# A change to a kernel

A Trainium2 kernel in Tile for eight cores. Each change is traced through the code before it is run; then its result is given, and at the end why.

## The inputs

From the reference program:

~~~python
kernel_name = 'mk_adj_resnorm_d1_adj_r2_5f6a17'
_drawn_inputs = setup_float32
def setup_float32(seed: int=0):
    np.random.seed(seed)
    _w = jnp.asarray
    def _rec_inputs():
        import jax
        import jax.numpy as jnp
        _gk = jax.random.key(0)
        x = -9.806e-05 + 1 * jax.random.normal(jax.random.fold_in(_gk, 1), (2048, 128), jnp.float32)
        _a = jax.random.bernoulli(jax.random.fold_in(_gk, 2), 0.00195312, (2048, 2048))
        _a = jnp.logical_or(_a, jnp.swapaxes(_a, -1, -2))
        _a = jnp.logical_or(_a, jnp.eye(2048, dtype=bool))
        _af = _a.astype(jnp.float32)
        _af = _af * jax.random.uniform(jax.random.fold_in(_gk, 3), (2048, 2048), jnp.float32, 0.05, 1)
        adj = _af
        return (x, adj)
    x, adj = _rec_inputs()
    def _L0_gnn_setup():
        import jax, jax.numpy as jnp
        import numpy as np
        N_NODE = 2048
        N_FEA_IN = 128
        N_FEA_OUT = 128
        key = jax.random.key(0)
        k_x, k_a, k_w, k_att = jax.random.split(key, 4)
        stdv_w = 1.0 / np.sqrt(N_FEA_OUT)
        stdv_a = 1.0 / np.sqrt(2 * N_FEA_OUT)
        X = jax.random.normal(k_x, (N_NODE, N_FEA_IN), dtype=jnp.float32)
        A = jax.random.uniform(k_a, (N_NODE, N_NODE), dtype=jnp.float32)
        W = jax.random.uniform(k_w, (N_FEA_IN, N_FEA_OUT), minval=-stdv_w, maxval=stdv_w, dtype=jnp.float32)
        a = jax.random.uniform(k_att, (1, 2 * N_FEA_OUT), minval=-stdv_a, maxval=stdv_a, dtype=jnp.float32)
        return {'X': X, 'A': A, 'W': W, 'a': a}
    _L0_gnn_all = _L0_gnn_setup()
    _L0_gnn_in = {k: v for k, v in _L0_gnn_all.items() if k in ('W', 'a')}
    del _L0_gnn_all
    return {'x': x, 'adj': adj, 'L0_gnn_W': _L0_gnn_in['W'], 'L0_gnn_a': _L0_gnn_in['a']}
def setup_float32(seed=0):
    import zlib
    import numpy as np
    out = dict(_drawn_inputs(seed))
    spreads = {}
    factors = {}
    for name, (base, spread) in spreads.items():
        noise = np.random.default_rng([zlib.crc32(name.encode()), seed]).standard_normal(out[name].shape)
        drawn = base * np.exp(spread * noise) if base else spread * noise
        out[name] = jnp.asarray(drawn.astype(out[name].dtype))
    for name, factor in factors.items():
        out[name] = (out[name] * factor).astype(out[name].dtype)
    return out
def setup_inputs():
    return {k: jnp.asarray(v).astype(jnp.bfloat16) for k, v in setup_float32(0).items()}
~~~

## The kernel

This version passes the check below.

~~~python
from concourse import mybir
from concourse.masks import make_identity
F32 = mybir.dt.float32
BF16 = mybir.dt.bfloat16
ALU = mybir.AluOpType
ACT = mybir.ActivationFunctionType
ENG = mybir.EngineType
N, F, P, C = 2048, 128, 128, 8
FH = F // 2
NT = N // P
R = N // C
GROUP = [list(range(8))]
def input_shard_spec():
    return {"adj": (("core_a", "core_b", "hbm"), None), "x": (("core_a", "core_b", "hbm"), None)}
def kernel(tc, ins, outs):
    nc = tc.nc
    x, adj, w, a = ins["x"], ins["adj"], ins["L0_gnn_W"], ins["L0_gnn_a"]
    out = outs[0]
    with (
        tc.sbuf_pool(name="const", bufs=1) as cp,
        tc.sbuf_pool(name="work", bufs=3) as wp,
        tc.sbuf_pool(name="att", bufs=10) as ap,
        tc.psum_pool(name="pb", bufs=7) as pb,
        tc.psum_pool(name="pT", bufs=1) as pT,
    ):
        nc.scalar.preload_act_table_set("natural_log_exp_and_others")
        ident = cp.tile([P, P], BF16, name="ident")
        make_identity(nc, ident[:])
        ones = cp.tile([P, P], BF16, name="ones")
        nc.gpsimd.memset(ones[:], 1.0)
        tiny = cp.tile([P, 1], F32, name="tiny")
        nc.gpsimd.memset(tiny[:], 6e-20)
        cen = cp.tile([P, F], BF16, name="cen")
        nc.gpsimd.tensor_scalar(cen[:], ident[:], 1.0 / F, None, op0=ALU.subtract)
        warm = cp.tile([P, 512], BF16, name="warm")
        nc.vector.memset(warm[:], 1.0)
        v_own = cp.tile([P, 2, P], BF16, name="v_own")
        f_own = cp.tile([P, 2, 3], F32, name="f_own")
        w_sb = cp.tile([P, F], BF16, name="w_sb")
        a_sb = cp.tile([P, 2 * F], BF16, name="a_sb")
        a_rows = [cp.tile([P, N], BF16, name=f"a_rows{h}") for h in range(2)]
        xo = cp.tile([P, 2, F], BF16, name="xo")
        av = adj[:, :].rearrange("(p h) k -> p h k", h=2)
        nc.sync.dma_start(out=w_sb[:], in_=w[:, :])
        nc.sync.dma_start(out=xo[:], in_=x[:, :].rearrange("(p h) f -> p h f", h=2))
        nc.sync.dma_start(out=a_sb[:], in_=a[0:1, :].broadcast_to([P, 2 * F]))
        for c in range(0, N, 1024):
            nc.sync.dma_start(out=a_rows[0][:, c:c + 1024], in_=av[:, 0, c:c + 1024])
        nc.sync.dma_start(out=a_rows[1][:, 0:1024], in_=av[:, 1, 0:1024])
        wa = cp.tile([P, 2], BF16, name="wa")
        scr = cp.tile([P, 2, F], BF16, name="scr")
        xoT = cp.tile([P, 2, P], BF16, name="xoT")
        v_all = cp.tile([P, 2 * C, P], BF16, name="v_all")
        f_all = cp.tile([P, C, 6], F32, name="f_all")
        ub = cp.tile([P, 2, P], BF16, name="ub")
        xwo = cp.tile([P, 2, F], BF16, name="xwo")
        xst = cp.tile([P, 2, 6], F32, name="xst")
        xmv = cp.tile([P, 2, 2], F32, name="xmv")
        xw = cp.tile([P, C, 2 * F], BF16, name="xw")
        aT = cp.tile([P, 2, NT, P], BF16, name="aT")
        g = cp.tile([P, NT, N], BF16, name="g")
        gt = [cp.tile([P, NT, P], BF16, name=f"gt{h}") for h in range(2)]
        tall0 = [cp.tile([P, C, FH], BF16, name=f"tall0{c}") for c in range(2)]
        tall1 = [cp.tile([P, C, FH], BF16, name=f"tall1{c}") for c in range(2)]
        every = cp.tile([P, C, 2 * F], BF16, name="every")
        def fac(t, c):
            return f_all[:, t % C, 3 * (t // C) + c:3 * (t // C) + c + 1]
        def heat(n, width=512):
            dummy = pb.tile([P, 512], F32, name="bank")
            for _ in range(n):
                nc.tensor.matmul(dummy[:, 0:width], lhsT=warm[:, 0:P], rhs=warm[:, 0:width], start=True, stop=True)
        def wa_half(i):
            sl = slice(F, 2 * F) if i == 0 else slice(0, F)
            nc.vector.scalar_tensor_tensor(
                out=scr[:, i, :], in0=w_sb[:], scalar=1.0, in1=a_sb[:, sl],
                op0=ALU.mult, op1=ALU.mult, accum_out=wa[:, i:i + 1])
        def a_col(h, t):
            hh, r = divmod(t, C)
            return a_rows[h][:, R * r + hh:R * r + hh + 2 * P - 1:2]
        def load_aT(h, q, eng):
            tp = pb.tile([P, 2, 2, P], BF16, name="bank")
            r0 = 2 * q
            for hh in range(2):
                for r in range(2):
                    nc.tensor.transpose(tp[:, hh, r, :], a_col(h, C * hh + r0 + r), ident[:])
            dst = aT[:, h].rearrange("p (hh r) i -> p hh r i", hh=2)[:, :, r0:r0 + 2, :]
            nc.vector.tensor_copy(dst, tp[:]) if eng == 0 else nc.scalar.copy(dst, tp[:])
        def g_part(k, lo, hi, cols=slice(0, P)):
            nc.vector.tensor_scalar(g[:, k, P * lo:P * hi].rearrange("p (t c) -> p t c", c=P)[:, :, cols], v_all[:, lo:hi, cols],
                                    fac(k, 0), fac(k, 1), op0=ALU.mult, op1=ALU.max)
        def att(at, nps, gts):
            n, m = at.shape[1], at.shape[2]
            sq = wp.tile([P, 4, P], F32, name="sq")[:, 0:n, 0:m]
            nc.scalar.activation(sq, nps, ACT.Abs)
            nc.scalar.activation(sq, sq, ACT.Ln, bias=tiny[:])
            e = wp.tile([P, 4, P], BF16, name="e")[:, 0:n, 0:m]
            nc.scalar.activation(e, sq, ACT.Exp, scale=-2.0)
            gn = wp.tile([P, 4, P], BF16, name="gn")[:, 0:n, 0:m]
            nc.vector.tensor_tensor(gn, nps, gts, op=ALU.mult)
            nc.vector.tensor_tensor(at, gn, e, op=ALU.mult)
        def att_tile(n):
            return ap.tile([P, 4, P], BF16, name="at")[:, 0:n, :]
        T_ps = [None, None]
        def add_T(h, j0, n, at):
            for jj in range(n):
                j = j0 + jj
                hh, r = divmod(j, C)
                nc.tensor.matmul(T_ps[h][:], lhsT=at[:, jj, :], rhs=xw[:, r, hh * F:hh * F + F], start=(j == 0), stop=(j == NT - 1))
        def num1(j0, n, parts=1):
            at = att_tile(n)
            w = P // parts
            for lo in range(0, P, w):
                nps = pb.tile([P, 4, P], F32, name="bank")[:, 0:n, 0:w]
                for jj in range(n):
                    j = j0 + jj
                    for k in range(NT):
                        nc.tensor.matmul(nps[:, jj, :], lhsT=g[:, k, j * P:(j + 1) * P], rhs=aT[:, 1, k, lo:lo + w],
                                         start=(k == 0), stop=(k == NT - 1))
                att(at[:, :, lo:lo + w], nps, gt[1][:, j0:j0 + n, lo:lo + w])
            return at
        with (
            tc.collective(replica_groups=GROUP, shared_outs=[v_all[:], f_all[:], xw[:], tall0[0][:], tall0[1][:], tall1[0][:], tall1[1][:], every[:]], sems=14) as cc,
            tc.manual_schedule(engines={ENG.PE, ENG.Pool}),
        ):
            done, *free = cc.sems
            sems = iter(free)
            sent = []
            def send(*pairs):
                sem = next(sems)
                inc = sum(cc.remote_dma_broadcast_einops(dst, src, remote_sem=sem, repeat="R p f -> S p R f", local_sem=done) for dst, src in pairs)
                sent.extend(src for _, src in pairs)
                cc.wait_inc(sem, inc, acquire=[dst for dst, _ in pairs])
            with tc.manual_schedule(engines={ENG.DVE, ENG.Activation}):
                heat(4)
                for h in range(2):
                    tp = pb.tile([P, P], BF16, name="bank")
                    nc.tensor.transpose(tp[:], xo[:, h, :], ident[:])
                    nc.vector.tensor_copy(xoT[:, h, :], tp[:]) if h == 0 else nc.scalar.copy(xoT[:, h, :], tp[:])
                wa_half(1)
                wa_half(0)
                heat(1)
                v_ps = [pb.tile([P, P], F32, name="bank") for _ in range(2)]
                s_ps = pb.tile([P, 2, 2], F32, name="bank")
                for h in range(2):
                    nc.tensor.matmul(v_ps[h][:], lhsT=wa[:, 1:2].broadcast_to([P, P]), rhs=xoT[:, h, :], start=True, stop=True)
                for h in range(2):
                    nc.tensor.matmul(s_ps[:, h, :], lhsT=xoT[:, h, :], rhs=wa[:], start=True, stop=True)
                nc.scalar.activation(v_own[:, 0, :], v_ps[0][:], ACT.Exp, scale=0.99)
                for c, by in [(0, 1.0), (1, 0.01)]:
                    nc.scalar.activation(f_own[:, 0, c:c + 1], s_ps[:, 0, 0:1], ACT.Exp, scale=by)
                nc.scalar.activation(v_own[:, 1, :], v_ps[1][:], ACT.Exp, scale=0.99)
                f_flat = f_own[:].rearrange("p h c -> p (h c)")
                send((v_all[:, 0:C, 0:P // 2], v_own[:, 0, 0:P // 2]))
                send((f_all[:, :, 0:2], f_flat[:, 0:2]))
                send((v_all[:, 0:C, P // 2:P], v_own[:, 0, P // 2:P]))
                send((v_all[:, C:2 * C, :], v_own[:, 1, :]))
                for h, c, by in [(0, 2, 0.99), (1, 0, 1.0), (1, 1, 0.01), (1, 2, 0.99)]:
                    nc.scalar.activation(f_own[:, h, c:c + 1], s_ps[:, h, c // 2:c // 2 + 1], ACT.Exp, scale=by)
                send((f_all[:, :, 2:6], f_flat[:, 2:6]))
                nc.scalar.dma_start(out=a_rows[1][:, 1024:2048], in_=av[:, 1, 1024:2048])
                u_ps = pb.tile([P, 2, P], F32, name="bank")
                nc.tensor.matmul(u_ps[:].rearrange("p h f -> p (h f)"), lhsT=wa[:, 0:1].broadcast_to([P, P]), rhs=xoT[:].rearrange("p h f -> p (h f)"), start=True, stop=True)
                nc.scalar.activation(ub[:], u_ps[:], ACT.Exp, scale=0.99)
                load_aT(0, 0, 0)
                load_aT(0, 1, 1)
                xw_ps = pb.tile([P, 2, F], F32, name="bank")
                for h in range(2):
                    nc.tensor.matmul(xw_ps[:, h, :], lhsT=xoT[:, h, :], rhs=w_sb[:], start=True, stop=True)
                load_aT(0, 2, 1)
                load_aT(0, 3, 1)
                load_aT(1, 0, 1)
                load_aT(1, 1, 1)
                for half in (slice(0, P // 2), slice(P // 2, P)):
                    g_part(0, 0, C, half)
                g_part(1, 0, C)
                for k in range(2):
                    g_part(k, C, 2 * C)
            for h in range(2):
                for j in range(NT):
                    nc.gpsimd.tensor_scalar(gt[h][:, j, :], ub[:, h, :], fac(j, 2), 1.0, op0=ALU.mult, op1=ALU.max)
            with tc.manual_schedule(engines={ENG.DVE}):
                nps0 = [pb.tile([P, 4, P], F32, name="bank") for _ in range(4)]
                def num0(k, js):
                    for j in js:
                        nc.tensor.matmul(nps0[j // 4][:, j % 4, :], lhsT=g[:, k, j * P:(j + 1) * P], rhs=aT[:, 0, k, :],
                                         start=(k == 0 and j % 4 == 0), stop=(k == NT - 1), skip_group_check=True)
                for lo in (0, C):
                    for k in range(2):
                        num0(k, range(lo, lo + C))
                for k in range(2, NT):
                    g_part(k, 0, NT)
                    if k in (7, 9):
                        h = k // 8
                        nc.vector.bn_stats(xst[:, h, :], xw_ps[:, h, :])
                        nc.vector.bn_aggr(xmv[:, h, :], xst[:, h, :])
                        nc.vector.tensor_scalar(xwo[:, h, :], xw_ps[:, h, :], xmv[:, h, 0:1], None, op0=ALU.subtract)
                    if k == 9:
                        send((xw[:], xwo[:].rearrange("p h f -> p (h f)")))
                    if k in (2, 3):
                        load_aT(1, k, 1)
                    num0(k, range(NT))
            def add_H(m, h, c, rs=range(C)):
                for r in rs:
                    nc.tensor.matmul(H[m][:, c * FH:c * FH + FH], lhsT=aT[:, m, C * h + r, :], rhs=(tall0, tall1)[h][c][:, r, :],
                                     start=False, stop=(h == 1 and r == C - 1), skip_group_check=True)
            T_ps[0] = pT.tile([P, F], F32, name="T")
            a0 = [att_tile(4) for _ in range(4)]
            for q in range(4):
                att(a0[q], nps0[q][:], gt[0][:, 4 * q:4 * q + 4, :])
            b0 = num1(0, 4)
            b1 = num1(4, 4)
            b2 = num1(8, 4)
            b3 = num1(12, 2)
            b4 = num1(14, 1)
            b5 = num1(15, 1)
            with tc.manual_schedule(engines={ENG.Activation}):
                for q in range(4):
                    add_T(0, 4 * q, 4, a0[q])
                for c in range(2):
                    tm0 = cp.tile([P, FH], BF16, name=f"tm0{c}")
                    nc.scalar.activation(tm0[:], T_ps[0][:, c * FH:c * FH + FH], ACT.Copy, scale=f_own[:, 0, 1:2])
                    send((tall0[c][:], tm0[:]))
                nc.scalar.preload_act_table_set("abs_reciprocal_sqrt_and_small")
                T_ps[1] = pb.tile([P, F], F32, name="bank")
                add_T(1, 0, 4, b0)
                add_T(1, 4, 4, b1)
                add_T(1, 8, 4, b2)
                add_T(1, 12, 2, b3)
                add_T(1, 14, 1, b4)
                add_T(1, 15, 1, b5)
                for c in range(2):
                    tm1 = cp.tile([P, FH], BF16, name=f"tm1{c}")
                    nc.vector.tensor_scalar(tm1[:], T_ps[1][:, c * FH:c * FH + FH], f_own[:, 1, 1:2], None, op0=ALU.mult)
                    send((tall1[c][:], tm1[:]))
                H = [pb.tile([P, F + 1], F32, name="bank") for _ in range(2)]
                for m in range(2):
                    nc.vector.memset(H[m][:, F:F + 1], (F * 1e-5) ** 0.5)
                heat(1)
                for m in range(2):
                    nc.tensor.matmul(H[m][:, 0:F], lhsT=xoT[:, m, :], rhs=cen[:], start=True, stop=False, skip_group_check=True)
                for c in range(2):
                    add_H(0, 0, c)
                    add_H(1, 0, c)
                add_H(0, 1, 0)
                add_H(1, 1, 0, range(3))
                add_H(0, 1, 1)
                add_H(1, 1, 0, range(3, C))
                add_H(1, 1, 1)
                ss = cp.tile([P, 2], F32, name="ss")
                rs = cp.tile([P, 2], F32, name="rs")
                sq = cp.tile([P, 2, F + 1], BF16, name="sq_h")
                ob = [cp.tile([P, F], BF16, name=f"ob{h}") for h in range(2)]
                for h in range(2):
                    nc.scalar.activation(sq[:, h, :], H[h][:], ACT.Square, accum_out=ss[:, h:h + 1])
                    nc.scalar.activation(rs[:, h:h + 1], ss[:, h:h + 1], ACT.Abs_reciprocal_sqrt, scale=1.0 / F)
                    nc.vector.tensor_scalar(ob[h][:], H[h][:, 0:F], rs[:, h:h + 1], None, op0=ALU.mult)
            cuts = [slice(0, 32), slice(32, 80), slice(80, P)]
            send((every[0:80, :, 0:F], ob[0][0:80, :]), (every[cuts[0], :, F:2 * F], ob[1][cuts[0], :]))
            send((every[cuts[1], :, F:2 * F], ob[1][cuts[1], :]))
            send((every[cuts[2], :, 0:F], ob[0][cuts[2], :]), (every[cuts[2], :, F:2 * F], ob[1][cuts[2], :]))
            cc.wait_inc(done, len(sent) * nc.gpsimd.remote_dma_broadcast_local_sem_inc, acquire_for_writing=sent, block_collective=True)
        for src in (w_sb, a_sb, xo, *a_rows, v_all, f_all, xw, *tall0, *tall1):
            nc.sync.keepalive_nop([nc.sync.lower_ap(src[:])])
        ov = out[:, :].rearrange("(r p h) f -> p r (h f)", p=P, h=2)
        for cut in cuts:
            nc.sync.dma_start(out=ov[cut], in_=every[cut])
        nc.sync.keepalive_nop([nc.sync.lower_ap(every[:])])
~~~

## The check

Each version is built for the chip and then run in the instruction-level simulator with its race detector on. The run must end, and the outputs must be finite and agree with the reference within bounds. A version can fail by a data race, a semaphore race, a deadlock, NaN or inf, wrong values, a read of memory that it has not written, or a refusal by the build. The simulator fills memory that was never written with NaN and refuses most reads of bytes that still belong to an earlier tile. Tile gives a tile its slot at its first write; tiles of one tag take their slots in the order in which the code first writes them, while other ready work may be reordered; a deadlock over slots is found when the kernel is built.

## Change 1, to the kernel above

~~~diff
--- before.py
+++ after.py
@@ -40,7 +40,7 @@
         a_sb = cp.tile([P, 2 * F], BF16, name="a_sb")
         a_rows = [cp.tile([P, N], BF16, name=f"a_rows{h}") for h in range(2)]
         xo = cp.tile([P, 2, F], BF16, name="xo")
-        av = adj[:, :].rearrange("(p h) k -> p h k", h=2)
+        av = adj[:, :].rearrange("(h p) k -> p h k", h=2)
         nc.sync.dma_start(out=w_sb[:], in_=w[:, :])
         nc.sync.dma_start(out=xo[:], in_=x[:, :].rearrange("(p h) f -> p h f", h=2))
         nc.sync.dma_start(out=a_sb[:], in_=a[0:1, :].broadcast_to([P, 2 * F]))
@@ -50,6 +50,7 @@
         wa = cp.tile([P, 2], BF16, name="wa")
         scr = cp.tile([P, 2, F], BF16, name="scr")
         xoT = cp.tile([P, 2, P], BF16, name="xoT")
+        xcol = xoT[:].rearrange("f c q -> f q c")
         v_all = cp.tile([P, 2 * C, P], BF16, name="v_all")
         f_all = cp.tile([P, C, 6], F32, name="f_all")
         ub = cp.tile([P, 2, P], BF16, name="ub")
@@ -62,7 +63,7 @@
         gt = [cp.tile([P, NT, P], BF16, name=f"gt{h}") for h in range(2)]
         tall0 = [cp.tile([P, C, FH], BF16, name=f"tall0{c}") for c in range(2)]
         tall1 = [cp.tile([P, C, FH], BF16, name=f"tall1{c}") for c in range(2)]
-        every = cp.tile([P, C, 2 * F], BF16, name="every")
+        every = cp.tile([P, C, 2, F], BF16, name="every")
         def fac(t, c):
             return f_all[:, t % C, 3 * (t // C) + c:3 * (t // C) + c + 1]
         def heat(n, width=512):
@@ -76,7 +77,7 @@
                 op0=ALU.mult, op1=ALU.mult, accum_out=wa[:, i:i + 1])
         def a_col(h, t):
             hh, r = divmod(t, C)
-            return a_rows[h][:, R * r + hh:R * r + hh + 2 * P - 1:2]
+            return a_rows[h][:, R * r + P * hh:R * r + P * hh + P]
         def load_aT(h, q, eng):
             tp = pb.tile([P, 2, 2, P], BF16, name="bank")
             r0 = 2 * q
@@ -125,9 +126,9 @@
             done, *free = cc.sems
             sems = iter(free)
             sent = []
-            def send(*pairs):
+            def send(*pairs, of="R p f", to="S p R f"):
                 sem = next(sems)
-                inc = sum(cc.remote_dma_broadcast_einops(dst, src, remote_sem=sem, repeat="R p f -> S p R f", local_sem=done) for dst, src in pairs)
+                inc = sum(cc.remote_dma_broadcast_einops(dst, src, remote_sem=sem, repeat=f"{of} -> {to}", local_sem=done) for dst, src in pairs)
                 sent.extend(src for _, src in pairs)
                 cc.wait_inc(sem, inc, acquire=[dst for dst, _ in pairs])
             with tc.manual_schedule(engines={ENG.DVE, ENG.Activation}):
@@ -142,9 +143,9 @@
                 v_ps = [pb.tile([P, P], F32, name="bank") for _ in range(2)]
                 s_ps = pb.tile([P, 2, 2], F32, name="bank")
                 for h in range(2):
-                    nc.tensor.matmul(v_ps[h][:], lhsT=wa[:, 1:2].broadcast_to([P, P]), rhs=xoT[:, h, :], start=True, stop=True)
-                for h in range(2):
-                    nc.tensor.matmul(s_ps[:, h, :], lhsT=xoT[:, h, :], rhs=wa[:], start=True, stop=True)
+                    nc.tensor.matmul(v_ps[h][:], lhsT=wa[:, 1:2].broadcast_to([P, P]), rhs=xcol[:, FH * h:FH * h + FH, :], start=True, stop=True)
+                for h in range(2):
+                    nc.tensor.matmul(s_ps[:, h, :], lhsT=xcol[:, FH * h:FH * h + FH, :], rhs=wa[:], start=True, stop=True)
                 nc.scalar.activation(v_own[:, 0, :], v_ps[0][:], ACT.Exp, scale=0.99)
                 for c, by in [(0, 1.0), (1, 0.01)]:
                     nc.scalar.activation(f_own[:, 0, c:c + 1], s_ps[:, 0, 0:1], ACT.Exp, scale=by)
@@ -159,13 +160,13 @@
                 send((f_all[:, :, 2:6], f_flat[:, 2:6]))
                 nc.scalar.dma_start(out=a_rows[1][:, 1024:2048], in_=av[:, 1, 1024:2048])
                 u_ps = pb.tile([P, 2, P], F32, name="bank")
-                nc.tensor.matmul(u_ps[:].rearrange("p h f -> p (h f)"), lhsT=wa[:, 0:1].broadcast_to([P, P]), rhs=xoT[:].rearrange("p h f -> p (h f)"), start=True, stop=True)
+                nc.tensor.matmul(u_ps[:].rearrange("p h f -> p (h f)"), lhsT=wa[:, 0:1].broadcast_to([P, P]), rhs=xcol, start=True, stop=True)
                 nc.scalar.activation(ub[:], u_ps[:], ACT.Exp, scale=0.99)
                 load_aT(0, 0, 0)
                 load_aT(0, 1, 1)
                 xw_ps = pb.tile([P, 2, F], F32, name="bank")
                 for h in range(2):
-                    nc.tensor.matmul(xw_ps[:, h, :], lhsT=xoT[:, h, :], rhs=w_sb[:], start=True, stop=True)
+                    nc.tensor.matmul(xw_ps[:, h, :], lhsT=xcol[:, FH * h:FH * h + FH, :], rhs=w_sb[:], start=True, stop=True)
                 load_aT(0, 2, 1)
                 load_aT(0, 3, 1)
                 load_aT(1, 0, 1)
@@ -237,7 +238,7 @@
                     nc.vector.memset(H[m][:, F:F + 1], (F * 1e-5) ** 0.5)
                 heat(1)
                 for m in range(2):
-                    nc.tensor.matmul(H[m][:, 0:F], lhsT=xoT[:, m, :], rhs=cen[:], start=True, stop=False, skip_group_check=True)
+                    nc.tensor.matmul(H[m][:, 0:F], lhsT=xcol[:, FH * m:FH * m + FH, :], rhs=cen[:], start=True, stop=False, skip_group_check=True)
                 for c in range(2):
                     add_H(0, 0, c)
                     add_H(1, 0, c)
@@ -255,13 +256,12 @@
                     nc.scalar.activation(rs[:, h:h + 1], ss[:, h:h + 1], ACT.Abs_reciprocal_sqrt, scale=1.0 / F)
                     nc.vector.tensor_scalar(ob[h][:], H[h][:, 0:F], rs[:, h:h + 1], None, op0=ALU.mult)
             cuts = [slice(0, 32), slice(32, 80), slice(80, P)]
-            send((every[0:80, :, 0:F], ob[0][0:80, :]), (every[cuts[0], :, F:2 * F], ob[1][cuts[0], :]))
-            send((every[cuts[1], :, F:2 * F], ob[1][cuts[1], :]))
-            send((every[cuts[2], :, 0:F], ob[0][cuts[2], :]), (every[cuts[2], :, F:2 * F], ob[1][cuts[2], :]))
+            for pieces in ([(0, 0, 64)], [(0, 64, P), (1, 0, 32)], [(1, 32, P)]):
+                send(*[(every[FH * h + lo // 2:FH * h + hi // 2], ob[h][lo:hi, :]) for h, lo, hi in pieces], to="S p R c f", of="R (p c) f")
             cc.wait_inc(done, len(sent) * nc.gpsimd.remote_dma_broadcast_local_sem_inc, acquire_for_writing=sent, block_collective=True)
         for src in (w_sb, a_sb, xo, *a_rows, v_all, f_all, xw, *tall0, *tall1):
             nc.sync.keepalive_nop([nc.sync.lower_ap(src[:])])
         ov = out[:, :].rearrange("(r p h) f -> p r (h f)", p=P, h=2)
         for cut in cuts:
-            nc.sync.dma_start(out=ov[cut], in_=every[cut])
+            nc.sync.dma_start(out=ov[cut], in_=every[cut].rearrange("p r h f -> p r (h f)"))
         nc.sync.keepalive_nop([nc.sync.lower_ap(every[:])])
~~~

### Trace

1. Hunks in order.
- `av`: the adjacency view becomes `"(h p) k -> p h k"`. It feeds `a_rows[0]` and `a_rows[1]`.
- `xcol`: a new view of `xoT`, `"f c q -> f q c"`, shape [128, 128, 2]. No new bytes.
- `every`: [P, C, 2F] becomes [P, C, 2, F].
- `a_col`: a step-2 slice becomes a contiguous slice at `R*r + P*hh`.
- `send`: new keywords `of` and `to`, with defaults.
- `v_ps`, `s_ps`, `u_ps`, `xw_ps` and `H` matmuls: operands come from `xcol`.
- Final sends: three loop trips, `pieces` 1, 2, 1, instead of pairs 2, 1, 2.
- Output DMA: `every[cut]` merged back to three dims.

2. Node numbering on the input side. `xo` still loads `"(p h) f -> p h f"`, so `xoT[f, c, q]` is local node 2q+c. `xcol[f, q, c]` walked with c innermost gives node 2q+c in ascending order. Slice h=0 has q 0..63, nodes 0..127; slice h=1 has q 64..127, nodes 128..255. `a_rows[h][p]` is now local row 128h+p. The two agree: half h, position i is node 128h+i.

3. `a_col` by hand. t=0: hh=0, r=0, columns 0:128. t=7: columns 1792:1920. t=8: hh=1, r=0, columns 128:256. t=15: 1792+128=1920, to 2048, inside N. Block t therefore holds global nodes 256(t%8)+128(t//8)+i. For the early loads, r0+r up to 3 reaches column 1024 at most, so the two 1024-column DMA pieces serve the same blocks as before. Tile orders the reads after those DMAs.

4. Do the factors use the same numbering? `v_own[:, h, :]` comes from `v_ps[h]`, whose column i is node 128h+i. `f_own[:, h, :]` comes from `s_ps[:, h, :]`, whose partition i is that node. After broadcast, `v_all[:, t, c]` is node 256(t%8)+128(t//8)+c, and `fac(t, c)` reads core t%C, half t//C, the same block. `g[:, k, ...]` pairs partition i of block k with `aT[:, h, k, :]`, whose partition i is column i of `a_col(h, k)`. These match for k=0, 7, 8 and 15.

5. The remaining inner users. `u_ps` is [P, 256] flat, with `rhs=xcol` streaming 2q+c = 0..255; viewed as [2, 128], half h, position i is node 128h+i, as `gt[h]` needs. `xw_ps[:, h, :]` has partition i as node 128h+i, so `xw[:, r, hh*F:...]` pairs with block j=(hh, r) in `add_T`. `tall0/tall1[c][:, r, :]` pair with `aT[:, m, C*h + r, :]`, again core r, half h. The `H` residual uses `xcol` slice m, rows 128m+i, the same rows as `add_H`. No user of parity halves remains among the printed lines.

6. Are the `xcol` operands legal? Each is an SBUF access whose dim 0 is 128 partitions. The later dims step 1 element (q) and 128 elements (c), both inside `xoT`'s 256-element row: last index 127+128=255. The Trainium skill says partitions come from dim 0 and later dims are element steps, so this is the permitted form. The moving counts are 64*2=128 and 128*2=256, under 512. The stationary count is 128 columns. The outputs are flat [P,128] and [P,256] against [64,2] and [128,2]: equal counts, unequal shapes. Whether the builder wants equal shapes is not shown; the element order is what the code intends.

7. Dependencies on `xoT`. Before, the h=0 matmul read one copy's output; now each reads both parities. Both copies, DVE for h=0 and ACT for h=1, precede `wa_half` and the matmuls in the code, and neither waits on the new readers. Tile tracks the overlap through the same tile, and `xcol` is only a view taken before the first write; nothing is read then. No cycle arises.

8. PSUM banks. The tags `bank` and `T` keep their order and number. The flags are unchanged. `s_ps` uses `start=True` for both halves in one bank with disjoint columns, single matmuls that accumulate nothing later, so clearing bits loses no data.

9. Final sends by hand. Piece (0,0,64): destination `every[0:32]`, source `ob[0][0:64]`. Trip 2: (0,64,128) to `every[32:64]`, and (1,0,32) to `every[64:80]`. Trip 3: (1,32,128) to `every[80:128]`. Source row l of half h is node 128h+l; under `(p c)`, l=2p'+c lands at partition 64h+l//2, slot c, that is node 2p+c. `ov` reads `"(r p h) f -> p r (h f)"`, node 256r+2p+h. These agree. The three trips cover partitions 0:32, 32:80 and 80:128 exactly, each both slots, which equal `cuts`, so no byte of `every` stays unwritten.

10. Does splitting source partitions mis-address? The Trainium skill warns that an SBUF-side DMA pattern whose non-leading dim steps whole partitions builds but reads along one partition. A source walked as [p, c, f] with c stepping one partition would be that form. The printed source is `ob[h][lo:hi, :]`, plain [(p c), f], and the destination is [p, c, f] for a fixed R, where c and f step inside the row. Walked in order, 64x128 elements equal 32x256 and the order is the same, with no partition step outside dim 0 on either side. Which form `remote_dma_broadcast_einops` lowers to is not printed. This remains the riskiest place, without a printed fault.

11. Semaphores. Sends: five before `xw`, one `xw`, two `tall0`, two `tall1`, three final = 13, plus `done` = 14, equal to `sems=14`. Each `wait_inc` uses the returned `inc`, so the arrival count follows the pattern. `sent` now gains 4 rather than 5 in the tail, and `done` waits on `len(sent)` times the per-send increment, so the constant adapts, given one local increment set per call as in the other sends. Trip 2 shares one semaphore between two pairs and waits for their sum, as the earlier two-pair sends did in form.

12. Order of reads and writes at the tail. Trip 1 needs only `ob[0]`; trip 2 adds `ob[1]`; Tile orders these after their DVE writes. The output DMA of a cut reads bytes acquired by the matching send's `acquire` list. `every[cut].rearrange("p r h f -> p r (h f)")` merges contiguous dims, 2*F=256 elements per r. `acquire_for_writing=sent` lists the new sources, and `block_collective=True` stays.

13. Space: `every` keeps 8*2*128*2 = 4096 bytes per partition; nothing else grows.

14. Weighing. The numbering is changed at every user consistently, the final regrouping restores the output order, and the semaphore count fits. The riskiest new access is the send from `ob[h][lo:hi, :]` with `of="R (p c) f"`; it closes on the printed shapes, where `every[FH * h + lo // 2:FH * h + hi // 2]` takes the row pair inside one partition. Next comes the acceptance of three-dim matmul operands against flat outputs. If either failed, a build refusal would be the likelier form. The forecast is that the version passes.

Verdict before the run: it passes the check (chance of passing: 73 in 100).

### Result

The version was refused by the build.

~~~text
AssertionError: matmul: the stationary operand (lhsT) lowers to [[256, 128], [1, 64], [128, 2]], which must be a [K, M] pattern with exactly one free dimension (got 3 dims including the partition dim); slice or rearrange lhsT so its free dims merge (the compiler back end: "RHS AP can only have one free dimension")
~~~

## Trying a fix

The message rejects a stationary operand lowered to `[[256, 128], [1, 64], [128, 2]]`: 128 partitions over a 256-element row, then 64 elements of step 1 and two of step 128. Those are q and c of `xcol[:, FH * h:FH * h + FH, :]`; a step of 128 is not 64 times 1, so they cannot merge. The new view `xcol` set this off. Its first use as `lhsT` is `s_ps`; `xw_ps` and the `H` matmul repeat the slip, while `v_ps` and `u_ps` only stream it. The repair must put each half's 128 nodes on one contiguous free dimension. Loading `xo` as `"(h p) f -> p h f"`, the numbering of `a_rows`, does so before the transposes, since nothing else computes from `xo`. A flat `xcol` then serves every user.

~~~diff
--- before.py
+++ after.py
@@ -43,5 +43,5 @@
         av = adj[:, :].rearrange("(h p) k -> p h k", h=2)
         nc.sync.dma_start(out=w_sb[:], in_=w[:, :])
-        nc.sync.dma_start(out=xo[:], in_=x[:, :].rearrange("(p h) f -> p h f", h=2))
+        nc.sync.dma_start(out=xo[:], in_=x[:, :].rearrange("(h p) f -> p h f", h=2))
         nc.sync.dma_start(out=a_sb[:], in_=a[0:1, :].broadcast_to([P, 2 * F]))
         for c in range(0, N, 1024):
@@ -51,5 +51,5 @@
         scr = cp.tile([P, 2, F], BF16, name="scr")
         xoT = cp.tile([P, 2, P], BF16, name="xoT")
-        xcol = xoT[:].rearrange("f c q -> f q c")
+        xcol = xoT[:].rearrange("f h q -> f (h q)")
         v_all = cp.tile([P, 2 * C, P], BF16, name="v_all")
         f_all = cp.tile([P, C, 6], F32, name="f_all")
@@ -144,7 +144,7 @@
                 s_ps = pb.tile([P, 2, 2], F32, name="bank")
                 for h in range(2):
-                    nc.tensor.matmul(v_ps[h][:], lhsT=wa[:, 1:2].broadcast_to([P, P]), rhs=xcol[:, FH * h:FH * h + FH, :], start=True, stop=True)
-                for h in range(2):
-                    nc.tensor.matmul(s_ps[:, h, :], lhsT=xcol[:, FH * h:FH * h + FH, :], rhs=wa[:], start=True, stop=True)
+                    nc.tensor.matmul(v_ps[h][:], lhsT=wa[:, 1:2].broadcast_to([P, P]), rhs=xcol[:, P * h:P * h + P], start=True, stop=True)
+                for h in range(2):
+                    nc.tensor.matmul(s_ps[:, h, :], lhsT=xcol[:, P * h:P * h + P], rhs=wa[:], start=True, stop=True)
                 nc.scalar.activation(v_own[:, 0, :], v_ps[0][:], ACT.Exp, scale=0.99)
                 for c, by in [(0, 1.0), (1, 0.01)]:
@@ -167,5 +167,5 @@
                 xw_ps = pb.tile([P, 2, F], F32, name="bank")
                 for h in range(2):
-                    nc.tensor.matmul(xw_ps[:, h, :], lhsT=xcol[:, FH * h:FH * h + FH, :], rhs=w_sb[:], start=True, stop=True)
+                    nc.tensor.matmul(xw_ps[:, h, :], lhsT=xcol[:, P * h:P * h + P], rhs=w_sb[:], start=True, stop=True)
                 load_aT(0, 2, 1)
                 load_aT(0, 3, 1)
@@ -239,5 +239,5 @@
                 heat(1)
                 for m in range(2):
-                    nc.tensor.matmul(H[m][:, 0:F], lhsT=xcol[:, FH * m:FH * m + FH, :], rhs=cen[:], start=True, stop=False, skip_group_check=True)
+                    nc.tensor.matmul(H[m][:, 0:F], lhsT=xcol[:, P * m:P * m + P], rhs=cen[:], start=True, stop=False, skip_group_check=True)
                 for c in range(2):
                     add_H(0, 0, c)
~~~

Each `lhsT` becomes 128 contiguous elements, and column 128h+i is node 128h+i, so the numbering of `a_rows`, the factors and the output stays consistent. Space, tags and semaphore counts do not move. The risk left is a fault hidden behind the refusal: the final sends with `of="R (p c) f"` split the source's partitions in pairs, and whether that call accepts and lowers such a pattern has not yet been seen. A pass is likelier than not. Chance of passing: 77 in 100.

The patched version was refused by the build.

~~~text
ValueError: Too many unknown variables in group ["p", "c"]
~~~

### A second try, on top of the first

The first fault is gone: no `lhsT` is refused, and a fault it hid now shows. The message names the group of p and c, which occurs only in `of="R (p c) f"` in the final sends. For the piece (0, 0, 64) the source `ob[h][lo:hi, :]` has 64 rows to divide into p times c; neither the string nor `send` gives a size for c, so both are unknown, and the destination's [32, 8, 2, 128] evidently does not supply one. The repair keeps each row on its own partition: `every[lo:hi, :, h, :]` takes `ob[h][lo:hi, :]` under the default pattern. Node 256r+128h+p then sits at partition p, so `ov` must read `(r h p)`.

~~~diff
--- before.py
+++ after.py
@@ -257,11 +257,11 @@
                     nc.vector.tensor_scalar(ob[h][:], H[h][:, 0:F], rs[:, h:h + 1], None, op0=ALU.mult)
             cuts = [slice(0, 32), slice(32, 80), slice(80, P)]
-            for pieces in ([(0, 0, 64)], [(0, 64, P), (1, 0, 32)], [(1, 32, P)]):
-                send(*[(every[FH * h + lo // 2:FH * h + hi // 2], ob[h][lo:hi, :]) for h, lo, hi in pieces], to="S p R c f", of="R (p c) f")
+            for pieces in ([(0, 0, 80), (1, 0, 32)], [(1, 32, 80)], [(0, 80, P), (1, 80, P)]):
+                send(*[(every[lo:hi, :, h, :], ob[h][lo:hi, :]) for h, lo, hi in pieces])
             cc.wait_inc(done, len(sent) * nc.gpsimd.remote_dma_broadcast_local_sem_inc, acquire_for_writing=sent, block_collective=True)
         for src in (w_sb, a_sb, xo, *a_rows, v_all, f_all, xw, *tall0, *tall1):
             nc.sync.keepalive_nop([nc.sync.lower_ap(src[:])])
-        ov = out[:, :].rearrange("(r p h) f -> p r (h f)", p=P, h=2)
+        ov = out[:, :].rearrange("(r h p) f -> p (r h) f", p=P, h=2)
         for cut in cuts:
-            nc.sync.dma_start(out=ov[cut], in_=every[cut].rearrange("p r h f -> p r (h f)"))
+            nc.sync.dma_start(out=ov[cut], in_=every[cut].rearrange("p r h f -> p (r h) f"))
         nc.sync.keepalive_nop([nc.sync.lower_ap(every[:])])
~~~

The sends have no group left to solve, and their bytes and sizes are those of the starting kernel's five pairs. Three trips keep 14 semaphores, and `done` counts `len(sent)`. Both halves of partitions 0:32, 32:80 and 80:128 arrive, so every output cut is written. The new `ov` puts 16 blocks of 128 rows in order; 128-element runs in its DMA are the one new form. A wrong order would show as values, but the indices close, so a pass is expected. Chance of passing: 90 in 100.

The patched version passed the check.

The run confirms both halves of the patch together, in the check and not on a chip. The patch cures both refusals. It gives up the row pairs: runs in `xo` and `ov` shrink from 256 to 128 elements, and no call passes `of` or `to` any more. The first cause's "a step of 128 is not 64 times 1" tests the wrong order: with q outside c, q would have to step 2 * 128 = 256. The first try's "must" is also stricter than the message, which asks for one free dimension and not for a contiguous one.

## Why change 1 failed

The first message gives the deciding rule for a matmul without a DoubleRow `perf_mode`: a stationary operand has exactly one free dimension once those that merge are merged. Before the change `lhsT=xoT[:, h, :]` protected these lines, with one run at step 1.

The second fault has its own rule, borne out by the second message: a group in a pattern may leave at most one size unknown. The default `"R p f -> S p R f"` has no group, so the old sends had nothing to solve. The patched sends return to it.

On a chip. The build refuses this version, so no program exists and nothing reaches a chip.

The trace in hindsight. Step 6 went wrong. It quoted the correct steps for q and c, and then concluded "so this is the permitted form" from the rule that partitions come from dim 0. That rule governs where partitions come from, not how many free dimensions a stationary operand may have. The step counted "128 columns" without testing a merge. Its comparison of shapes with the outputs concerns the moving operands only: the columns of `lhsT` become the output's partitions. Moving and stationary uses of `xcol` needed separate tests.

Step 10 asked how the paired source would be addressed, but not where the pattern gets the size of c. Its "no partition step outside dim 0 on either side" looks at the unsplit source: once `(p c)` is split, c steps one partition. Step 14 then said that the send "closes on the printed shapes"; the run on the first patch refused it. Step 14 did name a build refusal as the likelier form of a failure, and ranked the matmul operands second, but for the shape mismatch.

The counts of steps 3 and 11 hold: columns up to 2048, and 13 sends plus `done` making 14. The regrouping in step 9 is sound as arithmetic, but it took the size of c as given.

To carry over. When a rearranged view becomes the `lhsT` of a matmul without a DoubleRow `perf_mode`, write its lowered steps and counts and check that all free dimensions merge into one; test stationary uses separately from moving uses of the same view. When a pattern string splits a group, check that the call gives every size in it but one.
